# A change to a kernel

A Trainium2 kernel in raw Bass. Each change is traced through the code before it is run; then its result is given, and at the end why.

## The inputs

From the reference program:

~~~python
kernel_name = 'mk_hybrid_d1_jaxref_r8_591ad9'
~~~

The reference program's inputs, by name, type and shape:

~~~text
L0_attn_a_hidden_states: float32 [8, 512, 128]
L0_attn_a_ln_weight: float32 [128]
L0_attn_a_ln_bias: float32 [128]
L0_attn_a_k_weight: float32 [512, 128]
L0_attn_a_q_weight: float32 [512, 128]
L0_attn_a_bias: float32 [128]
L0_attn_b_w_qkv: float32 [384, 128]
L0_attn_b_w_out: float32 [128, 128]
L0_ffn_gate_w: float32 [128, 8]
L0_ffn_gate_b: float32 [8]
L0_ffn_w1: float32 [8, 128, 512]
L0_ffn_b1: float32 [8, 512]
L0_ffn_w2: float32 [8, 512, 128]
L0_ffn_b2: float32 [8, 128]
L0_ffn_ws1: float32 [128, 512]
L0_ffn_bs1: float32 [512]
L0_ffn_ws2: float32 [512, 128]
L0_ffn_bs2: float32 [128]
~~~

## The kernel

This version passes the check below. Parts that the changes do not touch are left out, as marked.

~~~python
from contextlib import ExitStack
import numpy as np
import concourse.bass as bass
from concourse import mybir
ALU = mybir.AluOpType
ACT = mybir.ActivationFunctionType
F32 = mybir.dt.float32
F16 = mybir.dt.float16
BF16 = mybir.dt.bfloat16
U32 = mybir.dt.uint32
I32 = mybir.dt.int32
AX = mybir.AxisListType
RMAX = bass.bass_isa.ReduceOp.max
P = 128
LN_EPS = 1e-5
HEADS, HEAD_DIM = 16, 8
E = 8
TPG = 4
# ... lines 19 to 25 stand in the diff
def wait(engine, semaphore, value):
    if isinstance(value, int) and value <= 0:
        return
    engine.wait_ge(semaphore, value)
def settle(engine, passed):
    engine.sem_inc(passed, 1)
def steps(engine, count, unroll, parts, table=None):
    most = max(lag for lag, _ in parts)
    first = unroll * (1 + -(-max(0, most - 1) // unroll)) if unroll > 2 else 2 * -(-(most + 1) // 2)
    loops = max(0, (count - first) // unroll)
    def straight(s):
        for lag, part in parts:
            u = s - lag
            if 0 <= u < count:
                part(u, u // unroll, u % unroll, *(table(u, 1) if table else ()))
    if loops < 2:
        for s in range(count + most):
            straight(s)
        return
    for s in range(first):
        straight(s)
    with engine.Fori(0, loops) as i:
        if table:
            known = table(i * unroll + (first - most), unroll + most)
        for k in range(unroll):
            for lag, part in parts:
                c = (k - lag) % unroll
                h = i + (first + k - lag - c) // unroll
                part(h * unroll + c, h, c, *([known[k - lag + most]] if table else ()))
    for s in range(first + loops * unroll, count + most):
        straight(s)
def build(nc, x_in, ln_w, ln_b, k_w, q_w, a_bias, w_qkv, w_out, gate_w, gate_b,
          w1, b1, w2, b2, ws1, bs1, ws2, bs2, out):
    B, S, D = x_in.shape
    NG = B * S // GT
    NT = NG * TPG
    TOK = NT * P
    assert D == P and S == GT
    REGION = TOK + RU
    UNITS = (2 * TOK + E * (RU - 1)) // RU
    UNITS = -(-UNITS // 4) * 4
    SPARE = UNITS - 2 * TOK // RU
    PADS = E + SPARE
    NA = 2 * NG
    WE = (E + 1) * HB * P
    routed = nc.dram_tensor("routed_rows", [E * REGION + SPARE * RU, ROW], F16).ap()
    results = nc.dram_tensor("expert_results", [2 * TOK + PADS * RU, D], F32).ap()
    ctx = ExitStack()
    with ctx:
        def sb(name, shape, dt=F32):
            return ctx.enter_context(nc.sbuf_tensor(name, shape, dt))
        def sem(name):
            return ctx.enter_context(nc.semaphore(name))
        X = sb("X", [P, NT, D])
        big = sb("big", [P, NA * 1024])
        w1_stage = big[:, 0:WE]
        w2_stage = big[:, WE:2 * WE]
# ... lines 83 to 92 left out
        W1H, W1L = sb("W1H", [P, WE], F16), sb("W1L", [P, WE], F16)
        W2H, W2L = sb("W2H", [P, WE], F16), sb("W2L", [P, WE], F16)
        KW, KT, QW = sb("KW", [P, HB, D]), sb("KT", [P, HB * P]), sb("QW", [P, HB, D])
        WQKV, WQKVT = sb("WQKV", [P, 3, D]), sb("WQKVT", [P, 3 * D])
        WO, WOT = sb("WO", [P, D]), sb("WOT", [P, D])
        GWT, GB = sb("GWT", [P, E]), sb("GB", [P, E])
        GS = sb("GS", [P, 2, E], F16)
# ... lines 100 to 104 left out
        identh = sb("identh", [P, P], F16)
        onesb, before = sb("onesb", [P, P], BF16), sb("before", [P, P], BF16)
# ... lines 107 to 109 left out
        unit_no = sb("unit_no", [P, UNITS])
        iota_i = sb("iota_i", [P, UNITS], I32)
        dest = sb("dest", [P, NT, 2], I32)
        halfneg, quarter, tiny = sb("halfneg", [P, 1]), sb("quarter", [P, 1]), sb("tiny", [P, 1])
        amax, amaxr = sb("amax", [P, 4]), sb("amaxr", [P, 4])
# ... lines 115 to 120 stand in the diff
        RS, VA, VB, EST = (sb(n, [P, NT]) for n in ("RS", "VA", "VB", "EST"))
        PB = sb("PB", [P, 2, HB, GT])
        quarters = PB[:].rearrange("p r b t -> p (r b t)")
        XN = quarters[:, 0:2 * GT].rearrange("p (r t d) -> p r t d", r=2, t=TPG)
# ... lines 125 to 133 left out
        XHL = carve([2 * TPG * ROW]).bitcast(F16).rearrange("p (r t c n) -> p r t c n", r=2, t=TPG, c=2)
        HF = SC
        pad_rows = carve([PADS * RS_TILES * ROW // 2]).bitcast(F16).rearrange("p (e r n) -> p e r n",
# ... lines 137 to 141 left out
        CBS, CT = carve([2, TPG, E + 1]), carve([2, TPG, P])[0:E + 1]
        SLQ = sb("SLQ", [P, 2, TPG, 2], U32)
        GW = sb("GW", [P, NT, 2])
        CB = sb("CB", [P, NT, E + 1])
        DD, TH = sb("DD", [P, NT]), sb("TH", [P, NT])
        IXF, SLF = sb("IXF", [P, NT, 2]), sb("SLF", [P, NT, 2])
# ... lines 148 to 153 left out
        URI = sb("URI", [P, UNITS], I32)
        UW, UB = sb("UW", [P, UNITS], I32), sb("UB", [P, UNITS], I32)
        routing_at = carved[0]
        LG, MX = carve([NT, E]), carve([NT, 8])
        IX = carve([NT, 8]).bitcast(U32)
        OH, CB2, EX, PLACE = carve([2, NT, E]), carve([2, NT, E]), carve([E, NT]), carve([NT, E])
        SLT = CB2
        assert carved[0] <= NA * 1024, carved[0]
        carved[0] = routing_at
        XG = carve([4 * ROW]).bitcast(F16).rearrange("p (u r n) -> p u r n", u=4, r=RS_TILES)
# ... lines 164 to 169 stand in the diff
        QF, KF = carve([2, GT]), carve([2, TPG, D])
        QP, KP = carve([2, GT]), carve([2, TPG, D])
        QM, KM = YSQ, RN
        VF = carve([2, TPG, D + 1])
# ... lines 174 to 176 left out
        OT = carve([2, GT])
        assert carved[0] <= NA * 1024, carved[0]
        PA = [ctx.enter_context(nc.psum_tensor(f"PA{i}", [P, 1024], F32)) for i in range(2)]
        PBk = [ctx.enter_context(nc.psum_tensor(f"PB{i}", [P, 512], F32)) for i in range(2)]
        PC = [ctx.enter_context(nc.psum_tensor(f"PC{i}", [P, 512], F32)) for i in range(2)]
        a_read = [sem(f"a_read{i}") for i in range(2)]
        b_read = [sem(f"b_read{i}") for i in range(2)]
        c_read = [sem(f"c_read{i}") for i in range(2)]
# ... lines 185 to 190 left out
        for layer in range(2):
            if layer:
                USES.append(("linear", (3 * per, 3 * per), (2 * per, 2 * per), (2 * per, 2 * per)))
            USES += [(f"gate{layer}", (0, 0), (per, per), (per, per)),
                     (f"route{layer}", (0, 0), (0, 0), (1, 1)),
                     (f"shared{layer}", (NA // 2, NA // 2), (per, per), (per, per)),
                     (f"routed{layer}", (half_units,) * 2, (half_units,) * 2, (half_units,) * 2)]
# ... lines 198 to 202 left out
                n += rings["ABC".index(ring)][slot]
            raise ValueError(part)
# ... lines 205 to 211 stand in the diff
            s_ready u_ready r_ready c_ready w_ready v_ready z_ready
            at_ready sq_ready p3_ready s6_ready p9_ready o_ready ss_ready rx_ready
            xh_ready xl_ready xt_ready gate_ready route_step pm_ready counts_ready places_ready
            gap_ready th_ready routed_out_ready rows_ready
# ... lines 216 to 222 stand in the diff
        s = {n: sem(n) for n in names}
        ROUTE_STEPS = 2 * NT + 13
# ... lines 225 to 229 left out
        scattered = [s[f"scattered{i}"] for i in range(2)]
# ... lines 231 to 243 left out
        def _(sp):
            sp.dma_start(X[:, 0:NT // 2, :], x_view[:, 0:NT // 2, :]).then_inc(s["x_loaded"], 16)
            sp.dma_start(X[:, NT // 2:NT, :], x_view[:, NT // 2:NT, :]).then_inc(s["x_loaded"], 16)
            sp.dma_start(KW[:], k_w.rearrange("(b p) d -> p b d", p=P)).then_inc(s["kw_loaded"], 16)
# ... lines 248 to 254 left out
            for dst, src in small:
                sp.dma_start(dst, src).then_inc(s["small_loaded"], 16)
            assert len(small) == 12
            sp.dma_start(w1_stage[:, 0:E * HB * P].rearrange("p (e n) -> p e n", e=E),
                         w1.rearrange("e d n -> d e n")).then_inc(s["w1_loaded"], 16)
            sp.dma_start(w1_stage[:, E * HB * P:WE], ws1).then_inc(s["w1_loaded"], 16)
            sp.dma_start(w2_stage[:, 0:E * HB * P].rearrange("p (e h d) -> p e h d", e=E, h=HB),
                         w2.rearrange("e (h p) d -> p e h d", p=P)).then_inc(s["w2_loaded"], 16)
            sp.dma_start(w2_stage[:, E * HB * P:WE].rearrange("p (h d) -> p h d", h=HB),
                         ws2.rearrange("(h p) d -> p h d", p=P)).then_inc(s["w2_loaded"], 16)
            for layer in range(2):
                sp.wait_ge(s["table_ready"], layer + 1)
                sp.wait_ge(s["pads_made"], 2)
                for e in range(E):
                    row = sp.value_load(PADI[0:1, e:e + 1], min_val=0, max_val=E * REGION - RU)
                    sp.dma_start(routed[bass.ds(row, RU), :].rearrange("(r p) n -> p r n", p=P),
                                 pad_rows[:, e, :, :]).then_inc(s["pads_stored"], 16)
                if layer == 0:
                    for t in range(SPARE):
                        r0 = E * REGION + t * RU
                        sp.dma_start(routed[r0:r0 + RU, :].rearrange("(r p) n -> p r n", p=P),
                                     pad_rows[:, E + t, :, :]).then_inc(s["pads_stored"], 16)
                sp.wait_ge(s["pads_stored"], 16 * (E * (layer + 1) + SPARE))
                for k in range(2):
                    sp.wait_ge(scattered[k], 16 * NT * (layer + 1))
# ... lines 280 to 285 stand in the diff
                                 routed[bass.ds(row, RU), :].rearrange("(r p) n -> p r n", p=P)).then_inc(xg_loaded[k], 16)
                steps(sp, UNITS, 4, [(0, load_rows)])
                for k in range(4):
                    sp.wait_ge(result_stored[k], 16 * RS_TILES * (UNITS // 4) * (layer + 1))
                def load_results(g, h, k):
                    wait(sp, s["x_moe"], layer * NG + g - 1)
                    sp.dma_start(YG[:, k, :].rearrange("p (t c) -> p t c", t=TPG),
                                 results_view[:, bass.ds(g * TPG, TPG), :]).then_inc(yg_loaded[k], 16)
                steps(sp, NG, 2, [(0, load_results)])
            def store(g, h, k):
                sp.wait_ge(s["x_moe"], NG + 1 + g)
                sp.dma_start(out_view[:, bass.ds(g * TPG, TPG), :],
                             X[:, bass.ds(g * TPG, TPG), :]).then_inc(s["stored"], 16)
            steps(sp, NG, 2, [(0, store)])
            sp.wait_ge(s["stored"], 16 * NG)
        @block.gpsimd
        def _(pool):
            made = [0]
            def const(ins):
                made[0] += 1
                ins.then_inc(s["consts_made"], 1)
# ... lines 307 to 332 left out
            const(pool.iota(iota_i[:], pattern=[[1, UNITS]], base=0, channel_multiplier=0))
            const(pool.tensor_copy(unit_no[:], iota_i[:]))
            const(pool.iota(dest[:], pattern=[[2 * P, NT], [1, 2]], base=0, channel_multiplier=2))
# ... lines 336 to 338 left out
                return pool.tensor_tensor(out=dst, in0=src, in1=halfneg[:].to_broadcast([P, n]), op=ALU.pow)
            pool.wait_ge(s["k_squares"], HB)
# ... lines 341 to 347 stand in the diff
                pool.tensor_tensor(out=X[:, bass.ds(g * TPG, TPG), :], in0=X[:, bass.ds(g * TPG, TPG), :],
                                   in1=ABIAS[:].unsqueeze(1).to_broadcast([P, TPG, D]),
                                   op=ALU.add).then_inc(s["bias_added"], 1)
            pool.wait_ge(s["small_loaded"], 16 * 12)
            steps(pool, NG, 2, [(0, add_bias)])
            def square(n, h, k):
# ... lines 354 to 360 stand in the diff
                pool.tensor_tensor(out=SC[:, k, :], in0=RR[:, k, :], in1=RR[:, k, :],
                                   op=ALU.mult).then_inc(s["s6_ready"], 1)
            def x_scale(n, h, k):
# ... lines 364 to 367 left out
                wait(pool, c_read[slot], used("C", "value", slot) + h)
# ... lines 369 to 372 left out
                power(RX[:, slot, :], RX[:, slot, :], TPG).then_inc(s["rx_ready"], 1)
            steps(pool, NA, 4, [(1, sixth), (4, x_scale)])
# ... lines 375 to 381 stand in the diff
                if layer:
                    pool.wait_ge(s["x_moe"], 1)
                    pool.memset(VF[:, :, :, D:D + 1], 1.0).then_inc(s["ones_made"], 1)
                def scatter(n, h, k):
# ... lines 386 to 392 stand in the diff
                            pool.indirect_dma_start(
                                routed, bass.IndirectOffsetOnAxis(ap=SLQ[:, slot, t, c:c + 1], axis=0),
                                XHL[:, slot, t, c, :], None).then_inc(scattered[slot], 16)
                steps(pool, NA, 4, [(0, scatter)])
                def store_results(u, h, k):
                    n = layer * UNITS + u
                    pool.wait_ge(c_read[k % 2], read("C", f"routed{layer}", k % 2, 2 * h + k // 2))
                    pool.wait_ge(s["dst_ready"], n + 1)
                    settle(pool, s["pool_passed"])
                    for r in range(RS_TILES):
                        pool.indirect_dma_start(
                            results, bass.IndirectOffsetOnAxis(ap=DST[:, k, r:r + 1], axis=0),
                            YT[:, k, r, :], None).then_inc(result_stored[k], 16)
                steps(pool, UNITS, 4, [(0, store_results)])
        @block.scalar
        def _(act):
# ... lines 409 to 415 left out
            def query_affine(g, h, k):
# ... lines 417 to 421 left out
                act.activation(QT[:, bass.ds(g * GT, GT)], PBk[k][:], ACT.Identity, scale=LNW[:],
                               bias=LNB[:]).then_inc(b_read[k], 1)
            def query_norm(g, h, k):
                act.wait_ge(s["norm_a"], g + 1)
                wait(act, s["qt_a"], g - 1)
                act.activation(RN[:, k, :], PC[k][:], ACT.Abs_reciprocal_sqrt,
                               bias=tiny[:]).then_inc(c_read[k], 1)
            act.wait_ge(s["consts_made"], CONSTS)
            root(1)
            root(2)
# ... lines 432 to 440 stand in the diff
                wait(act, s["z_ready"], n - 3)
                settle(act, s["act_passed"])
                act.activation(RR[:, k, :], u, ACT.Abs_reciprocal_sqrt, scale=-1.0,
                               bias=1.0).then_inc(s["r_ready"], 1)
            def half_angle(n, h, k):
                act.wait_ge(s["c_ready"], n + 1)
                act.activation(RR[:, k, :], RR[:, k, :], ACT.Square, scale=-1.0,
# ... lines 448 to 474 left out
            for layer in range(2):
                if layer:
                    root(roots(2))
                    def lin_exp(g, h, k):
# ... lines 479 to 489 left out
                        act.activation(VF[:, k, :, 0:D], kv[:, :, D:2 * D], ACT.Copy).then_inc(a_read[k], 1)
                    def lin_turn_out(g, h, k):
                        act.wait_ge(s["l_ot"], g + 1)
                        wait(act, s["l_fin"], g - 1)
                        act.activation(OT[:, k, :], PA[k][:, 0:GT], ACT.Copy).then_inc(a_read[k], 1)
                    def lin_turn_x(g, h, k):
                        act.wait_ge(s["l_xt"], g + 1)
                        wait(act, s["l_kv_ready"], g - 1)
                        act.activation(XTF[:, k, :], PBk[k][:], ACT.Copy).then_inc(b_read[k], 1)
                    steps(act, NG, 2, [(1, lin_exp), (0, lin_turn_x), (2, lin_turn_out)])
                def hi_part(g, h, k):
# ... lines 501 to 503 left out
                    act.activation(XR[:, bass.ds(g * TPG, TPG), 0:D], XNG[:, k, :, :], ACT.Copy,
                                   scale=X_SCALE).then_inc(s["xh_ready"], 1)
                def turn(g, h, k):
                    n = layer * NG + g
                    act.wait_ge(s["xt_ready"], n + 1)
                    act.activation(XT[:, bass.ds(g, 1), :, :].rearrange("p a c t -> p (a c t)"),
                                   PBk[k][:].bitcast(F16), ACT.Copy).then_inc(b_read[k], 1)
# ... lines 511 to 517 stand in the diff
                steps(act, NG, 2, [(0, hi_part), (1, turn)])
                act.wait_ge(s["gap_ready"], layer + 1)
                act.activation(TH[:], DD[:], ACT.Tanh, scale=0.5).then_inc(s["th_ready"], 1)
                def gates_slot(n, h, k):
# ... lines 522 to 525 left out
                    act.activation(CBS[:, slot, :, :], CB[:, bass.ds(g * TPG, TPG), :],
                                   ACT.Copy).then_inc(s["cbs_ready"], 1)
                def turn_gates(n, h, k):
# ... lines 529 to 533 left out
                    act.activation(CT[:, slot, :, :].rearrange("p t c -> p (t c)"),
                                   PBk[slot][0:E + 1, :], ACT.Copy).then_inc(b_read[slot], 1)
                def shared_gelu(n, h, k):
# ... lines 537 to 539 left out
                    for b in range(2):
                        col = E * HB + 2 * (k % 2) + b
                        ins = act.activation(HF[:, k, b * GT:(b + 1) * GT], PA[k % 2][:, b * GT:(b + 1) * GT],
                                             ACT.Gelu, scale=INV1, bias=B1T[:, col:col + 1])
                    ins.then_inc(a_read[k % 2], 1)
                wait(act, s["hl_ready"], layer * NA)
                wait(act, s["rhl_ready"], layer * UNITS)
                act.wait_ge(s["routed_out_ready"], layer + 1)
                steps(act, NA, 4, [(0, shared_gelu), (1, turn_gates), (0, gates_slot)])
                def routed_gelu(u, h, k, b1_at):
                    m = layer * UNITS + u
                    act.wait_ge(s["rh_ready"], m + 1)
                    wait(act, s["rhl_ready"], m - 3)
                    settle(act, s["act_passed"])
                    for b in range(HB):
                        ins = act.activation(HF[:, k, b * RU:(b + 1) * RU], PA[k % 2][:, b * RU:(b + 1) * RU],
                                             ACT.Gelu, scale=INV1, bias=B1T[:, bass.ds(b1_at + b, 1)])
                    ins.then_inc(a_read[k % 2], 1)
                def routed_out(u, h, k, _):
# ... lines 559 to 567 stand in the diff
                      table_values(mybir.EngineType.Activation, UB, HB))
        @block.tensor
        def _(pe):
            pe.wait_ge(s["consts_made"], CONSTS)
            pe.wait_ge(s["k_normed"], HB)
            for b in range(HB):
                last = pe.transpose(PBk[0][:, b * P:(b + 1) * P], KW[:, b, :], ident[:])
            last.then_inc(s["setup_t"], 1)
# ... lines 576 to 580 left out
            pe.transpose(PC[0][:, 0:nb], B1R[:], ident[0:nb, 0:nb]).then_inc(s["setup_t"], 1)
            def query_turn(g, h, k):
                pe.wait_ge(s["xn_done"], TPG * (g + 1))
                wait(pe, b_read[k], used("B", "query", k) + h)
                for t in range(TPG):
                    last = pe.transpose(PBk[k][:, t * P:(t + 1) * P], XN[:, k, t, :], ident[:])
                last.then_inc(s["yt_a"], 1)
# ... lines 588 to 592 left out
            def score(n, h, k):
# ... lines 594 to 596 left out
                for b in range(2):
                    blk = 2 * (k % 2) + b
                    last = pe.matmul(PA[k % 2][:, b * GT:(b + 1) * GT], KT[:, blk * P:(blk + 1) * P],
# ... lines 600 to 603 left out
            def value(n, h, k):
# ... lines 605 to 609 left out
                for t in range(TPG):
                    for b in range(HB):
                        last = pe.matmul(PC[slot][:, t * D:(t + 1) * D], PB[:, slot, b, t * P:(t + 1) * P],
# ... lines 613 to 615 left out
            for layer in range(2):
                if layer:
                    part = "linear"
                    def lin_qkv(g, h, k):
# ... lines 620 to 623 left out
                        for t in range(TPG):
                            last = pe.matmul(PA[k][:, t * 2 * D:(t + 1) * 2 * D],
                                             XTF[:, k, t * P:(t + 1) * P], WQKVT[:, D:3 * D])
                        last.then_inc(s["l_kv_ready"], 1)
                    def lin_state(g, h, k):
# ... lines 629 to 631 left out
                        for t in range(TPG):
                            last = pe.matmul(PBk[k][:, 0:D + 1], KF[:, k, t, :], VF[:, k, t, :],
                                             start=(t == 0), stop=(t == TPG - 1))
                        last.then_inc(s["l_state"], 1)
                    def lin_out(g, h, k):
# ... lines 637 to 639 left out
                        for t in range(TPG):
                            last = pe.matmul(PA[k][:, t * 256:t * 256 + D + HEADS],
                                             QF[:, k, t * P:(t + 1) * P], KVM[:, k, :])
                        last.then_inc(s["l_out"], 1)
                    def lin_turn_out(g, h, k):
                        pe.wait_ge(a_read[k], read("A", part, k, 3 * h + 1))
                        for t in range(TPG):
                            last = pe.transpose(PA[k][:, t * P:(t + 1) * P], OB2[:, k, t, :], ident[:])
                        last.then_inc(s["l_ot"], 1)
                    def lin_turn_x(g, h, k):
                        pe.wait_ge(s["xn_done"], 2 * NT + TPG * (g + 1))
                        wait(pe, b_read[k], used("B", part, k) + 2 * h)
                        for t in range(TPG):
                            last = pe.transpose(PBk[k][:, t * P:(t + 1) * P], XN[:, k, t, :], ident[:])
                        last.then_inc(s["l_xt"], 1)
                    def lin_project(g, h, k):
                        pe.wait_ge(a_read[k], read("A", part, k, 3 * h + 2))
                        wait(pe, c_read[k], used("C", part, k) + 2 * h + 1)
                        for t in range(TPG):
                            last = pe.matmul(PC[k][:, t * D:(t + 1) * D], OT[:, k, t * P:(t + 1) * P], WOT[:])
# ... lines 660 to 664 left out
                def turn(g, h, k):
# ... lines 666 to 669 left out
                    for c in range(2):
                        for t in range(TPG):
                            o = c * GT + t * P
                            last = pe.transpose(t16[:, o:o + P],
# ... lines 674 to 676 left out
                def gate(g, h, k):
                    pe.wait_ge(b_read[k], read("B", gp, k, h))
                    wait(pe, c_read[k], used("C", gp, k) + h)
                    for t in range(TPG):
                        for i, (c, w) in enumerate(((0, 0), (0, 1), (1, 0), (1, 1))):
                            x = XT[:, bass.ds(g, 1), c, t * P:(t + 1) * P].rearrange("p a t -> p (a t)")
                            last = pe.matmul(PC[k][:, t * E:(t + 1) * E], x, GS[:, w, :],
# ... lines 684 to 695 left out
                def shared_up(n, h, k):
                    g, m = 2 * h + k // 2, layer * NA + n
                    wait(pe, a_read[k % 2], used("A", sp_, k % 2) + 2 * h + k // 2)
                    for b in range(2):
# ... lines 700 to 704 left out
                        last = pe.matmul(o, W1L[:, c:c + P], xh, start=False, stop=True)
                    last.then_inc(s["h1_ready"], 1)
                def gate_turn(n, h, k):
# ... lines 708 to 712 left out
                    for t in range(TPG):
                        last = pe.transpose(PBk[slot][0:E + 1, t * P:(t + 1) * P], CBS[:, slot, t, :], ident[:])
                    last.then_inc(s["cbt_ready"], 1)
                def shared_down(n, h, k):
# ... lines 717 to 720 left out
                    wait(pe, c_read[slot], used("C", sp_, slot) + h)
                    pe.wait_ge(b_read[slot], read("B", sp_, slot, h))
                    for t in range(TPG):
                        o = PC[slot][:, t * D:(t + 1) * D]
                        for b in range(HB):
                            c = (E * HB + b) * P
                            hh, hl = HH[:, slot, b, t * P:(t + 1) * P], HL[:, slot, b, t * P:(t + 1) * P]
                            pe.matmul(o, hh, W2H[:, c:c + P], start=(b == 0), stop=False)
                            pe.matmul(o, hh, W2L[:, c:c + P], start=False, stop=False)
# ... lines 730 to 736 stand in the diff
                def routed_turn(u, h, k, _):
                    pe.wait_ge(xg_loaded[k], 16 * (layer * (UNITS // 4) + h + 1))
                    wait(pe, b_read[k % 2], used("B", rp, k % 2) + 2 * h + k // 2)
                    t16 = PBk[k % 2][:, 0:RU].bitcast(F16)
                    for c in range(2):
                        for r in range(RS_TILES):
                            o = c * RU + r * P
                            last = pe.transpose(t16[:, o:o + P], XG[:, k, r, c * P:(c + 1) * P], identh[:])
                    last.then_inc(s["tr_ready"], 1)
                def routed_up(u, h, k, w_at):
# ... lines 747 to 749 left out
                    for b in range(HB):
# ... lines 751 to 754 left out
                        last = pe.matmul(o, W1L[:, at], xh, start=False, stop=True)
                    last.then_inc(s["rh_ready"], 1)
                def routed_down(u, h, k, w_at):
# ... lines 758 to 760 left out
                    for r in range(RS_TILES):
                        o = PC[k % 2][:, r * D:(r + 1) * D]
                        for b in range(HB):
# ... lines 764 to 768 left out
                            last = pe.matmul(o, hh, W2L[:, at], start=False, stop=(b == HB - 1))
# ... lines 770 to 774 left out
        def _(dve):
            xg = lambda g: bass.ds(g * TPG, TPG)
# ... lines 777 to 820 left out
            def normalise_a(g, h, k):
# ... lines 822 to 824 left out
            def query(g, h, k):
                dve.wait_ge(c_read[k], read("C", "query", k, h))
# ... lines 827 to 839 left out
            dve.tensor_copy(B1T[:], PC[0][:, 0:(E + 1) * HB]).then_inc(c_read[0], 1)
            dve.wait_ge(s["x_loaded"], 32)
# ... lines 842 to 854 stand in the diff
            dve.tensor_reduce(amax[:, 3:4], B1T[:], AX.X, ALU.max,
                              apply_absolute_value=True).then_inc(s["amax_made"], 1)
            dve.wait_ge(s["amax_reduced"], 1)
            made = [0]
            def scale(ins):
                made[0] += 1
                ins.then_inc(s["scales_made"], 1)
                dve.wait_ge(s["scales_made"], made[0])
# ... lines 863 to 867 left out
            scale(dve.tensor_scalar(scl[:, 0:3], scl[:, 0:3], 2.0 ** 14, None, ALU.mult))
            scale(dve.tensor_scalar(SH, SH, 2.0 ** 15, None, ALU.mult))
            scale(dve.tensor_scalar(INV1, scl[:, 8:9], 2.0 ** -14 / X_SCALE, None, ALU.mult))
            scale(dve.tensor_scalar(INVG, scl[:, 10:11], 2.0 ** -14 / X_SCALE, None, ALU.mult))
            scale(dve.scalar_tensor_tensor(INV2, scl[:, 9:10], 2.0 ** -29, bound, ALU.mult, ALU.mult))
            scale(dve.tensor_tensor(SB, S2, SH, ALU.mult))
            assert made[0] == SCALE_STEPS
            dve.tensor_scalar(B2A[:], B2A[:], SB[0:E + 1], None, ALU.mult).then_inc(s["bias_scaled"], 1)
            dve.tensor_scalar(GS[:, 0, :], GWT[:], SG, None, ALU.mult).then_inc(s["gate_split"], 1)
# ... lines 877 to 889 stand in the diff
                dve.tensor_scalar(SC[:, k, :], PA[k % 2][:], 1.0 - 1e-6, -1.0 + 1e-6, ALU.min,
                                  ALU.max).then_inc(a_read[k % 2], 1)
            def cosine(n, h, k):
                dve.wait_ge(s["r_ready"], n + 1)
                dve.scalar_tensor_tensor(RR[:, k, :], big[:, bass.ds(n * 1024, 1024)], 1.0, RR[:, k, :], ALU.subtract,
                                         ALU.mult).then_inc(s["c_ready"], 1)
            def tangent(n, h, k):
                dve.wait_ge(s["v_ready"], n + 1)
                dve.tensor_tensor(big[:, bass.ds(n * 1024, 1024)], SC[:, k, :], RR[:, k, :],
# ... lines 899 to 910 left out
            def add_values(n, h, k):
# ... lines 912 to 916 left out
                for t in range(TPG):
                    row = X[:, bass.ds(g * TPG + t, 1), :].rearrange("p a d -> p (a d)")
                    last = dve.scalar_tensor_tensor(row, PC[slot][:, t * D:(t + 1) * D],
# ... lines 920 to 926 left out
            for layer in range(2):
# ... lines 928 to 993 left out
                def routing():
# ... lines 995 to 1023 left out
                    dve.tensor_tensor(PADF[:], EX[:, :, NT - 1], tiles[:, :, NT - 1],
                                      ALU.add).then_inc(c_read[0], 1)
                    dve.wait_ge(s["places_ready"], layer + 1)
                    dve.tensor_tensor(PLACE, PC[1][:, 0:NT * E].rearrange("p (t e) -> p t e", t=NT),
                                      EX.rearrange("p e t -> p t e"), ALU.add).then_inc(c_read[1], 1)
                    for k in range(2):
                        dve.wait_ge(c_read[k], read("C", rt, k, 0))
                    step(*[dve.tensor_tensor(SLT[:, c, :, :], PLACE, OH[:, c, :, :], ALU.mult)
                           for c in range(2)])
                    for c in range(2):
                        ins = dve.tensor_reduce(SLF[:, :, c], SLT[:, c, :, :], AX.X, ALU.add)
                        if c == 0:
                            step(ins)
                    ins.then_inc(s["routed_out_ready"], 1)
# ... lines 1038 to 1040 left out
                def rows(n, h, k):
                    if k % 2:
                        return
                    g, slot = 2 * h + k // 2, k // 2
                    wait(dve, scattered[slot], 16 * 2 * TPG * (layer * per + h))
# ... lines 1046 to 1053 stand in the diff
                    dve.wait_ge(a_read[k % 2], read("A", sp_, k % 2, 2 * h + k // 2))
                    g = 2 * h + k // 2
                    wait(dve, s["y_ready"], layer * NG + g - 1)
                    b = slice(2 * (k % 2), 2 * (k % 2) + 2)
# ... lines 1058 to 1060 left out
                    dve.scalar_tensor_tensor(HL[:, slot, b, :], hf, SH, HH[:, slot, b, :], ALU.mult,
                                             ALU.subtract).then_inc(s["hl_ready"], 1)
                def shared_add(n, h, k):
# ... lines 1064 to 1067 left out
                    dve.scalar_tensor_tensor(X[:, xg(g), :], PC[slot][:].rearrange("p (t d) -> p t d", t=TPG),
                                             INV2, X[:, xg(g), :], ALU.mult, ALU.add).then_inc(c_read[slot], 1)
                def table():
                    n = [layer * TABLE_STEPS]
                    def step(ins):
                        n[0] += 1
                        ins.then_inc(s["table_step"], 1)
# ... lines 1075 to 1104 left out
                wait(dve, s["rhl_ready"], layer * UNITS)
                table()
                steps(dve, NA, 4, [(3, shared_add), (0, later_rows), (0, shared_split)])
                def routed_copy(u, h, k):
                    m = layer * UNITS + u
                    dve.wait_ge(s["tr_ready"], m + 1)
                    wait(dve, s["rh_ready"], m - 1)
                    dve.tensor_copy(XT2[:, k % 2, :, :].rearrange("p c t -> p (c t)"),
                                    PBk[k % 2][:, 0:RU].bitcast(F16)).then_inc(b_read[k % 2], 1)
                def routed_dest(u, h, k):
# ... lines 1115 to 1121 stand in the diff
                    wait(dve, s["ro_ready"], m - 1)
                    dve.tensor_scalar(HHF[:, k % 2, 0:HB * RU], HF[:, k, 0:HB * RU], SH, None,
                                      ALU.mult).then_inc(s["rhh_ready"], 1)
                    dve.wait_ge(s["rhh_ready"], m + 1)
                    dve.scalar_tensor_tensor(HLF[:, k % 2, 0:HB * RU], HF[:, k, 0:HB * RU], SH, HHF[:, k % 2, 0:HB * RU],
                                             ALU.mult, ALU.subtract).then_inc(s["rhl_ready"], 1)
                steps(dve, UNITS, 4, [(0, routed_copy), (2, routed_split), (2, routed_dest)])
                def combine(g, h, k):
# ... lines 1130 to 1145 stand in the diff
                    def bn_combined(g, h, k):
                        dve.wait_ge(s["x_moe"], g + 1)
                        settle(dve, s["dve_passed"])
                        bn(2, g)
                    steps(dve, NG, 2, [(0, combine), (1, bn_combined)])
# ... lines 1151 to 1170 left out
~~~

## The check

Each version is built for the chip and then run in the instruction-level simulator with its race detector on. The run must end, and the outputs must be finite and agree with the reference within bounds. A version can fail by a data race, a semaphore race, a deadlock, NaN or inf, wrong values, a read of memory that it has not written, or a refusal by the build. The simulator fills memory that was never written with NaN and refuses most reads of bytes that still belong to an earlier tile.

## Change 1, to the kernel above

~~~diff
--- before.py
+++ after.py
@@ -19,7 +19,8 @@
 GT = TPG * P
 HB = 4
 X_SCALE = 1024.0
-ROW = 2 * P + 2
+ROW = 2 * P + 4
+AT_DEST, AT_GATE = 2 * P, 2 * P + 2
 QUARTER_PI = float(np.pi / 4)
 RS_TILES = 2
 RU = RS_TILES * P
@@ -115,6 +116,7 @@
         scl = sb("scl", [P, 12])
         S1, S2, SG, SH = (scl[:, i:i + 1] for i in range(4))
         INV1, INV2, INVG, SB = (scl[:, i:i + 1] for i in range(4, 8))
+        peaks = sb("peaks", [P, 2, NG])
         kss, krs = sb("kss", [P, HB]), sb("krs", [P, HB])
         BN = sb("BN", [P, NT, 6])
         MEAN, VAR = sb("MEAN", [P, NT]), sb("VAR", [P, NT])
@@ -164,6 +166,7 @@
         XT2 = carve([2 * RU]).bitcast(F16).rearrange("p (u c t) -> p u c t", u=2, c=2)
         YT = carve([4, RS_TILES, D])
         DST = sb("DST", [P, 4, RS_TILES], U32)
+        GI = sb("GI", [P, 4, RS_TILES])
         YG = RR[:, 0:2, :]
         assert carved[0] <= NA * 1024, carved[0]
         carved[0] = parts_at
@@ -205,7 +208,7 @@
         def read(ring, part, slot, n):
             return used(ring, part, slot) + n + 1
         names = """x_loaded kw_loaded small_loaded w1_loaded w2_loaded consts_made
-            scales_made amax_made amax_reduced gate_split bias_scaled w_hi w_split
+            scales_made peak_made amax_made amax_reduced gate_split bias_scaled w_hi w_split
             k_squares k_prepared k_rs k_normed setup_t wot_copied pool_passed act_passed dve_passed
             bn_done stat_step var_ready root_ready xn_done
             yt_a ysq_a norm_a qt_a bias_added
@@ -216,7 +219,7 @@
             cbs_ready cbt_ready scattered0 scattered1 h1_ready hh_ready hl_ready y_ready
             table_step table_ready pads_made pads_stored
             xg_loaded0 xg_loaded1 xg_loaded2 xg_loaded3 tr_ready rh_ready rhh_ready
-            rhl_ready ro_ready dst_ready result_stored0 result_stored1 result_stored2
+            rhl_ready ro_ready dst_ready gate_scaled result_stored0 result_stored1 result_stored2
             result_stored3 yg_loaded0 yg_loaded1 x_moe1 x_moe
             l_xt l_q_ready l_kv_ready l_qe l_ke l_qf l_kf l_vf
             l_state l_kvm l_out l_nrm l_rnr l_ot l_fin ones_made stored""".split()
@@ -280,6 +283,7 @@
                 def load_rows(u, h, k):
                     wait(sp, s["tr_ready"], layer * UNITS + u - 3)
                     wait(sp, s["dst_ready"], layer * UNITS + u - 3)
+                    wait(sp, s["gate_scaled"], layer * UNITS + u - 3)
                     row = sp.value_load(URI[0:1, bass.ds(u, 1)], min_val=0,
                                         max_val=E * REGION + (SPARE - 1) * RU)
                     sp.dma_start(XG[:, k, :, :],
@@ -341,7 +345,7 @@
             pool.tensor_scalar(kss[:], kss[:], 1e-24, None, ALU.max).then_inc(s["k_prepared"], 1)
             pool.wait_ge(s["k_prepared"], 1)
             power(krs[:], kss[:], HB).then_inc(s["k_rs"], 1)
-            pool.wait_ge(s["amax_made"], 4)
+            pool.wait_ge(s["amax_made"], 3)
             pool.partition_all_reduce(amaxr[:], amax[:], P, RMAX).then_inc(s["amax_reduced"], 1)
             def add_bias(g, h, k):
                 pool.wait_ge(s["xn_done"], TPG * (g + 1))
@@ -354,7 +358,7 @@
                 pool.wait_ge(a_read[k % 2], read("A", "score", k % 2, 2 * h + k // 2))
                 pool.tensor_tensor(out=big[:, bass.ds(n * 1024, 1024)], in0=SC[:, k, :], in1=SC[:, k, :],
                                    op=ALU.mult).then_inc(s["u_ready"], 1)
-            pool.wait_ge(s["w_split"], 2)
+            pool.wait_ge(s["w_split"], 4)
             steps(pool, NA, 4, [(0, square)])
             def sixth(n, h, k):
                 pool.wait_ge(s["p3_ready"], n + 1)
@@ -375,7 +379,7 @@
             pool.wait_ge(s["at_ready"], NA)
             pool.memset(pad_rows[:], 0.0).then_inc(s["pads_made"], 1)
             pool.wait_ge(s["pads_made"], 1)
-            pool.iota(pad_rows[:, :, :, 2 * P:ROW].bitcast(I32),
+            pool.iota(pad_rows[:, :, :, AT_DEST:AT_GATE].bitcast(I32),
                       pattern=[[RU, PADS], [P, RS_TILES], [0, 1]], base=2 * TOK,
                       channel_multiplier=1).then_inc(s["pads_made"], 1)
             for layer in range(2):
@@ -386,7 +390,7 @@
                     if k % 2:
                         return
                     slot = k // 2
-                    pool.wait_ge(s["rows_ready"], 3 * (layer * NG + 2 * h + k // 2 + 1))
+                    pool.wait_ge(s["rows_ready"], 4 * (layer * NG + 2 * h + k // 2 + 1))
                     settle(pool, s["pool_passed"])
                     for t in range(TPG):
                         for c in range(2):
@@ -432,9 +436,11 @@
             steps(act, NG, 2, [(1, query_norm), (0, query_affine)])
             act.wait_ge(s["scales_made"], SCALE_STEPS)
             act.wait_ge(s["w1_loaded"], 32)
-            act.activation(W1H[:], w1_stage, ACT.Copy, scale=S1).then_inc(s["w_hi"], 1)
             act.wait_ge(s["w2_loaded"], 32)
-            act.activation(W2H[:], w2_stage, ACT.Copy, scale=S2).then_inc(s["w_hi"], 1)
+            for hi, stage, scale_ in ((W1H, w1_stage, S1), (W2H, w2_stage, S2)):
+                for c in range(2):
+                    part_ = slice(c * WE // 2, (c + 1) * WE // 2)
+                    act.activation(hi[:, part_], stage[:, part_], ACT.Copy, scale=scale_).then_inc(s["w_hi"], 1)
             def inverse_cosine(n, h, k):
                 act.wait_ge(s["u_ready"], n + 1)
                 u = big[:, bass.ds(n * 1024, 1024)]
@@ -511,7 +517,7 @@
                 root(roots(1 + 2 * layer))
                 wait(act, s["h1_ready"], layer * NA)
                 wait(act, s["xl_ready"], layer * NG)
-                wait(act, s["rows_ready"], layer * 3 * NG)
+                wait(act, s["rows_ready"], layer * 4 * NG)
                 if layer == 0:
                     act.wait_ge(s["s_ready"], NA)
                     act.wait_ge(s["o_ready"], NG)
@@ -559,9 +565,12 @@
                     m = layer * UNITS + u
                     act.wait_ge(s["ro_ready"], m + 1)
                     wait(act, result_stored[k], 16 * RS_TILES * (layer * (UNITS // 4) + h))
+                    act.wait_ge(s["gate_scaled"], m + 1)
                     settle(act, s["act_passed"])
-                    act.activation(YT[:, k, :, :].rearrange("p r d -> p (r d)"), PC[k % 2][:, 0:RS_TILES * D],
-                                   ACT.Copy, scale=INV2).then_inc(c_read[k % 2], 1)
+                    for r in range(RS_TILES):
+                        last = act.activation(YT[:, k, r, :], PC[k % 2][:, r * D:(r + 1) * D],
+                                              ACT.Copy, scale=GI[:, k, r:r + 1])
+                    last.then_inc(c_read[k % 2], 1)
                 act.wait_ge(s["table_ready"], layer + 1)
                 act.wait_ge(s["hl_ready"], (layer + 1) * NA)
                 steps(act, UNITS, 4, [(3, routed_out), (0, routed_gelu)],
@@ -730,7 +739,7 @@
                             pe.matmul(o, hl, W2H[:, c:c + P], start=False, stop=False)
                         last = pe.matmul(o, CT[:, slot, t, :], B2A[:], start=False, stop=True)
                     last.then_inc(s["y_ready"], 1)
-                pe.wait_ge(s["w_split"], 2)
+                pe.wait_ge(s["w_split"], 4)
                 pe.wait_ge(s["bias_scaled"], 1)
                 steps(pe, NA, 4, [(0, shared_up), (1, gate_turn), (2, shared_down)])
                 rp = f"routed{layer}"
@@ -842,13 +851,16 @@
             dve.wait_ge(s["consts_made"], CONSTS)
             steps(dve, NG, 2, [(0, lambda g, h, k: bn(0, g))])
             statistics(0)
-            steps(dve, NG, 2, [(2, query), (0, normalise_a)])
+            def largest_weights(g, h, k):
+                n = WE // NG
+                for i, stage in ((0, w1_stage), (1, w2_stage)):
+                    dve.tensor_reduce(peaks[:, i, bass.ds(g, 1)], stage[:, bass.ds(g * n, n)], AX.X, ALU.max,
+                                      apply_absolute_value=True).then_inc(s["peak_made"], 1)
             dve.wait_ge(s["w1_loaded"], 32)
             dve.wait_ge(s["w2_loaded"], 32)
-            dve.tensor_reduce(amax[:, 0:1], w1_stage, AX.X, ALU.max,
-                              apply_absolute_value=True).then_inc(s["amax_made"], 1)
-            dve.tensor_reduce(amax[:, 1:2], w2_stage, AX.X, ALU.max,
-                              apply_absolute_value=True).then_inc(s["amax_made"], 1)
+            steps(dve, NG, 2, [(0, normalise_a), (2, query), (0, largest_weights)])
+            dve.wait_ge(s["peak_made"], 2 * NG)
+            dve.tensor_reduce(amax[:, 0:2], peaks[:], AX.X, ALU.max).then_inc(s["amax_made"], 1)
             dve.tensor_reduce(amax[:, 2:3], GWT[:], AX.X, ALU.max,
                               apply_absolute_value=True).then_inc(s["amax_made"], 1)
             dve.wait_ge(c_read[0], 1)
@@ -877,13 +889,13 @@
             dve.wait_ge(s["gate_split"], 1)
             dve.scalar_tensor_tensor(GS[:, 1, :], GWT[:], SG, GS[:, 0, :], ALU.mult,
                                      ALU.subtract).then_inc(s["gate_split"], 1)
-            dve.wait_ge(s["w_hi"], 1)
-            dve.scalar_tensor_tensor(W1L[:], w1_stage, S1, W1H[:], ALU.mult,
-                                     ALU.subtract).then_inc(s["w_split"], 1)
-            dve.wait_ge(s["w_hi"], 2)
-            dve.scalar_tensor_tensor(W2L[:], w2_stage, S2, W2H[:], ALU.mult,
-                                     ALU.subtract).then_inc(s["w_split"], 1)
-            dve.wait_ge(s["w_split"], 2)
+            n = 0
+            for lo, hi, stage, scale_ in ((W1L, W1H, w1_stage, S1), (W2L, W2H, w2_stage, S2)):
+                for c in range(2):
+                    part_, n = slice(c * WE // 2, (c + 1) * WE // 2), n + 1
+                    dve.wait_ge(s["w_hi"], n)
+                    dve.scalar_tensor_tensor(lo[:, part_], stage[:, part_], scale_, hi[:, part_], ALU.mult,
+                                             ALU.subtract).then_inc(s["w_split"], 1)
             def clip(n, h, k):
                 dve.wait_ge(s["s_ready"], n + 1)
                 wait(dve, s["z_ready"], n - 3)
@@ -1046,8 +1058,10 @@
                     settle(dve, s["dve_passed"])
                     dve.tensor_copy(XHL[:, slot, :, :, 0:2 * P], XR[:, xg(g), :].unsqueeze(2).to_broadcast(
                         [P, TPG, 2, 2 * P])).then_inc(s["rows_ready"], 1)
-                    dve.tensor_copy(XHL[:, slot, :, :, 2 * P:ROW].bitcast(I32),
+                    dve.tensor_copy(XHL[:, slot, :, :, AT_DEST:AT_GATE].bitcast(I32),
                                     dest[:, xg(g), :].unsqueeze(3)).then_inc(s["rows_ready"], 1)
+                    dve.tensor_copy(XHL[:, slot, :, :, AT_GATE:ROW].bitcast(F32),
+                                    GW[:, xg(g), :].unsqueeze(3)).then_inc(s["rows_ready"], 1)
                     dve.tensor_copy(SLQ[:, slot, :, :], SLF[:, xg(g), :]).then_inc(s["rows_ready"], 1)
                 def shared_split(n, h, k):
                     m, slot = layer * NA + n, k // 2
@@ -1115,7 +1129,9 @@
                     m = layer * UNITS + u
                     dve.wait_ge(xg_loaded[k], 16 * (layer * (UNITS // 4) + h + 1))
                     wait(dve, result_stored[k], 16 * RS_TILES * (layer * (UNITS // 4) + h))
-                    dve.tensor_copy(DST[:, k, :], XG[:, k, :, 2 * P:ROW].bitcast(U32).rearrange("p r n -> p (r n)")).then_inc(s["dst_ready"], 1)
+                    dve.tensor_copy(DST[:, k, :], XG[:, k, :, AT_DEST:AT_GATE].bitcast(U32).rearrange("p r n -> p (r n)")).then_inc(s["dst_ready"], 1)
+                    dve.tensor_scalar(GI[:, k, :], XG[:, k, :, AT_GATE:ROW].bitcast(F32).rearrange("p r n -> p (r n)"),
+                                      INV2, None, ALU.mult).then_inc(s["gate_scaled"], 1)
                 def routed_split(u, h, k):
                     m = layer * UNITS + u
                     dve.wait_ge(a_read[k % 2], read("A", rp, k % 2, 2 * h + k // 2))
@@ -1130,16 +1146,11 @@
                     n = layer * NG + g
                     dve.wait_ge(yg_loaded[k], 16 * (layer * NG // 2 + h + 1))
                     dve.wait_ge(c_read[k], read("C", sp_, k, h))
-                    for t in range(TPG):
-                        row = X[:, bass.ds(g * TPG + t, 1), :].rearrange("p a d -> p (a d)")
-                        for c in range(2):
-                            gate = GW[:, bass.ds(g * TPG + t, 1), c]
-                            y = YG[:, k, (2 * t + c) * D:(2 * t + c + 1) * D]
-                            ins = dve.scalar_tensor_tensor(row, y, gate, row, ALU.mult, ALU.add)
-                            if c == 0:
-                                ins.then_inc(s["x_moe1"], 1)
-                                dve.wait_ge(s["x_moe1"], TPG * n + t + 1)
-                    ins.then_inc(s["x_moe"], 1)
+                    x = X[:, xg(g), :]
+                    y = YG[:, k, :].rearrange("p (t c d) -> p t c d", t=TPG, c=2)
+                    dve.tensor_tensor(x, y[:, :, 0, :], x, ALU.add).then_inc(s["x_moe1"], 1)
+                    dve.wait_ge(s["x_moe1"], n + 1)
+                    dve.tensor_tensor(x, y[:, :, 1, :], x, ALU.add).then_inc(s["x_moe"], 1)
                 if layer:
                     steps(dve, NG, 2, [(0, combine)])
                 else:
~~~

### Trace

1. Hunks in order.
- `ROW` goes from 258 to 260 f16, with `AT_DEST = 256` and `AT_GATE = 258`.
- New buffers are `peaks` [P,2,NG] and `GI` [P,4,2]. New semaphores are `peak_made` and `gate_scaled`.
- `load_rows` also waits on `gate_scaled`.
- Pool: `amax_made` wait 4→3, `w_split` wait 2→4, the pad iota's columns are now written `AT_DEST:AT_GATE`, and the scatter waits on four `rows_ready` per group.
- ScalarE: W1H/W2H are made in halves (four `w_hi`). `routed_out` uses `GI` as scale, in two activations.
- TensorE: `w_split` wait 4.
- VectorE: `normalise_a` now precedes `query`, `largest_weights` joins that loop, the weight split runs in halves, and the trailing `w_split` wait goes. `rows` writes the gate, `routed_dest` writes `GI`, and `combine` becomes two adds.

2. Row layout. `XHL` is carved as 2·4·ROW fp32 words, which is 2·2·4·260 f16 and matches r=2, t=4, c=2. `XG` takes 4·260 words = 8·260 f16, matching u=4, r=2. `pad_rows` uses ROW//2 = 130 words per row, exactly. A row is 520 bytes, so dest lies at byte 512 and gate at 516; every row start is a multiple of 8 bytes. That meets the element-alignment rule the Trainium skill gives under SBUF. The carve growth is one word per row, under the printed `assert carved[0] <= NA * 1024`.

3. Are the gate bytes always written before they are read? Token rows get them from `XHL[..., AT_GATE:ROW].bitcast(F32)` ← `GW[:, xg(g), :].unsqueeze(3)`, shapes [P,4,2,1] on both sides. Pad and spare rows get 0.0 from `pool.memset(pad_rows[:], 0.0)`, and the iota overwrites columns 256:258 only. A pad's gate is therefore 0 and its result is a finite 0 sent to a pad slot. No NaN enters by that path.

4. Is `GW` written before `rows`? Its writer is in left-out lines. What is printed: ScalarE makes `TH` after `gap_ready`, before its shared loop; `SLT = CB2` aliases the routing tail onto the array that, by its name, builds the gate matrix, which suggests the gates come before `SLF`. `rows` already needs `SLF`, so it follows routing. The writer itself is unseen; nothing printed contradicts that order.

5. `rows_ready` count. `rows` now issues feature copy, dest, gate and `SLQ`: four increments. Group 0 releases at 4, group 1 at 8, the last of layer 0 at 4·NG, and layer 1's first at 4(NG+1). ScalarE's `layer * 4 * NG` agrees. Slot reuse of `XHL` is still held by `wait(dve, scattered[slot], ...)`.

6. `amax`. The producers are the `[:, 0:2]` reduction, column 2 and column 3, three increments, and the pool waits for 3. `peaks` gets two increments per g, so 2·NG, and `dve.wait_ge(s["peak_made"], 2 * NG)` stands before the reading reduction. This matters because the Trainium skill, on VectorE's drain, says the drain alone does not make a same-engine read-after-write safe. Absolute values were taken in the first stage, so a plain max is right in the second. Coverage: n = WE//NG with WE = 9·4·128 = 4608; NG = 4, 8 or 16 divide it (1152, 576, 288). Here `NG = B * S // GT` is 8·512 // 512 = 8.

7. Moved order: `normalise_a(s)` now comes before `query(s-2)`. Could it deadlock? `normalise_a(2)` can need at most the transposes of g=0, and `query_turn(0)` needs only `xn_done` 4 and a free bank. In a middle step s, `query_turn(s-2)` needs `b_read` from `query_affine(s-4)`, which on ScalarE comes after `query_norm(s-5)`, which waits `qt_a` for `query(s-7)`. That is already past. No cycle. Could it race on `XN[:, k]`? The release wait of `normalise_a` is in lines 822-824, left out; `query_turn` signals `yt_a`, the natural release, but the wait is not visible. `query` itself works on `c_read` and `qt_a`, not on `XN` as far as printed. This stays a residual doubt.

8. Weight loads are waited for before that loop. SP issues them with no printed wait on VectorE progress, so the loop only starts later. The stages are not disturbed while read: pool's `square` writes `big` only after `w_split` 4.

9. Split halves. ScalarE increments `w_hi` in the order W1 low half, W1 high half, W2 low, W2 high; VectorE waits 1, 2, 3, 4 in that same order. The slices 0:2304 and 2304:4608 cover all of WE. With the `w_split` wait removed, the next VectorE work is `clip`, writing `SC`; `tangent` writes `big` only after `v_ready`, whose chain starts at the pool's `square` behind `w_split` 4. `SC` is live alongside every `big` block, so it cannot share those bytes. TensorE waits 4 before reading W1L/W2L. The removed wait is covered.

10. `GI` traffic. `routed_dest(u)` writes slot k=u%4 after `result_stored[k]` reaches 32·(layer·UNITS/4 + h). For u=4, h=1: 32, meaning unit 0's stores landed, which followed `c_read` from the last activation reading `GI[:, 0]`. ScalarE reads only after `gate_scaled` ≥ m+1. `XG` reuse: `load_rows(4)` waits `gate_scaled` ≥ 1, so unit 0's gate has been read; u=5 needs 2. Layer offsets are consistent.

11. Does ScalarE's new wait close a cycle? `routed_out(s-3)` already needed `ro_ready`, hence `routed_split(s-3)`. `routed_dest(s-3)` is the very next VectorE part at the same lag, and its waits are a landed load and the stores of unit s-7. Pool's store of s-7 needs `routed_out(s-7)` and `dst_ready`, both earlier. No cycle.

12. `routed_out` operands: `GI[:, k, r:r+1]` is an fp32 [P,1] scale; PC columns r·128 to (r+1)·128 hold tokens on partitions, matching `XG[:, k, r]`. Only the second activation increments; ScalarE's queue is strict FIFO per the Trainium skill's PSUM page.

13. `combine`. YT already carries gate·INV2, and the expert bias enters through `CT` and `B2A`, so x + y0 + y1 is the same sum. `YG` splits as t=4, c=2, d=128, matching the old offset (2t+c)·D. `x_moe1` rises once per group; the wait n+1 with n = layer·NG+g matches, and it orders the in-place second add. Both inputs start at partition 0.

14. Weighing: every printed count, shape and reuse closes. The riskiest new access is ScalarE's read of `GI`, closed by `act.wait_ge(s["gate_scaled"], m + 1)` and, for rewriting, the `result_stored[k]` wait. The remaining doubts are the unseen waits of `normalise_a` and the writer of `GW`; a race there would be the first failure. The forecast is a pass.

Verdict before the run: it passes the check (chance of passing: 82 in 100).

### Result

The version produced NaN or inf.

~~~text
NonfiniteError: big has 3 nan elements, 0.009014423076923078%
~~~

## Trying a fix

The message counts 3 NaN elements in `big`, 0.009014423 %, hence 33280 elements, which is 128 x 260: one `XHL[:, slot, t, c, :]`, carved from `big` and read as f16 by the scatter. Step 3 asked only whether the gate bytes are written. The new copy stores fp32 `GW` bits in two f16 columns. A low half is an arbitrary 16-bit pattern; 2046 of 65536 are f16 NaNs, about 4 in 128 gates. Destination integers escaped only by being small. A repair can move the mixed row under a type that claims no float meaning. Typing `routed` and the DMA sides as U32 keeps the exact gate; `load_rows` and the pad stores carry the same rows and change too. Features and gates are still examined where they are read as f16 and fp32.

~~~diff
--- before.py
+++ after.py
@@ -70,5 +70,5 @@
     NA = 2 * NG
     WE = (E + 1) * HB * P
-    routed = nc.dram_tensor("routed_rows", [E * REGION + SPARE * RU, ROW], F16).ap()
+    routed = nc.dram_tensor("routed_rows", [E * REGION + SPARE * RU, ROW // 2], U32).ap()
     results = nc.dram_tensor("expert_results", [2 * TOK + PADS * RU, D], F32).ap()
     ctx = ExitStack()
@@ -272,10 +272,10 @@
                     row = sp.value_load(PADI[0:1, e:e + 1], min_val=0, max_val=E * REGION - RU)
                     sp.dma_start(routed[bass.ds(row, RU), :].rearrange("(r p) n -> p r n", p=P),
-                                 pad_rows[:, e, :, :]).then_inc(s["pads_stored"], 16)
+                                 pad_rows[:, e, :, :].bitcast(U32)).then_inc(s["pads_stored"], 16)
                 if layer == 0:
                     for t in range(SPARE):
                         r0 = E * REGION + t * RU
                         sp.dma_start(routed[r0:r0 + RU, :].rearrange("(r p) n -> p r n", p=P),
-                                     pad_rows[:, E + t, :, :]).then_inc(s["pads_stored"], 16)
+                                     pad_rows[:, E + t, :, :].bitcast(U32)).then_inc(s["pads_stored"], 16)
                 sp.wait_ge(s["pads_stored"], 16 * (E * (layer + 1) + SPARE))
                 for k in range(2):
@@ -287,5 +287,5 @@
                     row = sp.value_load(URI[0:1, bass.ds(u, 1)], min_val=0,
                                         max_val=E * REGION + (SPARE - 1) * RU)
-                    sp.dma_start(XG[:, k, :, :],
+                    sp.dma_start(XG[:, k, :, :].bitcast(U32),
                                  routed[bass.ds(row, RU), :].rearrange("(r p) n -> p r n", p=P)).then_inc(xg_loaded[k], 16)
                 steps(sp, UNITS, 4, [(0, load_rows)])
@@ -397,5 +397,5 @@
                             pool.indirect_dma_start(
                                 routed, bass.IndirectOffsetOnAxis(ap=SLQ[:, slot, t, c:c + 1], axis=0),
-                                XHL[:, slot, t, c, :], None).then_inc(scattered[slot], 16)
+                                XHL[:, slot, t, c, :].bitcast(U32), None).then_inc(scattered[slot], 16)
                 steps(pool, NA, 4, [(0, scatter)])
                 def store_results(u, h, k):
~~~

All printed transfers of the row now carry 130 U32 words, the same 520 bytes, so no gate half is taken for an f16 number. Row offsets still scale by one row, and every start is a multiple of four bytes. Counts and waits stay. The risks are an unprinted use of `routed` as f16, and a second fault behind this one, such as the unseen waits of `normalise_a`. A pass is likely. Chance of passing: 85 in 100.

The patched version passed the check.

The pass confirms that moving the rows as U32 clears the refusal; it does not test each hunk alone, and the patched version was not run on a chip. The same bytes move, so the patch only quieted the check, and it gives up the float check on features in transit.

## Why change 1 failed

The deciding rule is read from the message's element count and borne out by the passing patch: a DMA operand is checked for finite values under the dtype of the view through which it is read, whatever the bytes mean. Before the change the F16 row carried f16 features and integer row numbers, whose patterns passed. The upper half of a gate between 0 and 1 is harmless too.

Only the simulator's check objects, not a chip: the Trainium skill's DMA page calls the default op a memcpy and, float32r destinations apart, makes a cast only where dtypes differ (not run).

The trace in hindsight. Step 3 fell short. It asked only whether the gate bytes were written, checked the zeros in the pads, and closed with "No NaN enters by that path". Step 2 had found the row layout and its alignment sound but never asked under which dtype those bytes are moved.

The printed code showed it: `routed` is declared `F16`, and the scatter source `XHL[:, slot, t, c, :]` is an F16 view whose last two columns are the halves of a fp32 number.

Step 14 named the read of `GI` as the riskiest access, but the gate's trip through `scatter` came earlier, and its forecast of a pass was false. The counts recounted in steps 5, 6, 9 and 10 hold.

To carry over. When a change packs data of another type into a row with a float dtype, check the dtype of the view through which each DMA reads those bytes: a simulator that checks finiteness by the view's dtype can read the bits of an ordinary value, such as half of an fp32 number, as NaN.
